# Reordering of work across all five engines around the first Strassen group (g = FIRST) of the graph-attention kernel: sum transposes, layernorm scales, softmax, statistics and the waits between them

A Trainium2 kernel in raw Bass, reviewed for correctness before it was run.

## The reference

~~~python
import numpy as np
import jax
import jax.numpy as jnp
def _softmax(x, axis=-1):
    return jax.nn.softmax(x, axis=axis)
def _gelu(x):
    return jax.nn.gelu(x, approximate=True)
def _silu(x):
    return jax.nn.silu(x)
def _sigmoid(x):
    return jax.nn.sigmoid(x)
def _layernorm(x, axis=-1, eps=1e-05):
    m = jnp.mean(x, axis=axis, keepdims=True)
    v = jnp.var(x, axis=axis, keepdims=True)
    return (x - m) / jnp.sqrt(v + eps)
def _scatter_add(tgt, idx, src, axis=0):
    return tgt.at[idx].add(src)
def _segment_sum(src, seg, n):
    return jax.ops.segment_sum(src, seg, n)
kernel_name = 'mk_adj_preln_d1_adj_r2_e262c9'
def setup_inputs(seed: int=0):
    np.random.seed(seed)
    _w = jnp.asarray
    def _rec_inputs():
        import jax
        import jax.numpy as jnp
        _gk = jax.random.key(seed)
        x = -0.0002422 + 1 * jax.random.normal(jax.random.fold_in(_gk, 1), (64, 128, 512), jnp.float32)
        _w = (1.0 + jnp.arange(128, dtype=jnp.float32)) ** (-0.5)
        _w = _w / _w.mean()
        _pij = jnp.clip(0.03125 * _w[:, None] * _w[None, :], 0.0, 1.0)
        _a = jax.random.uniform(jax.random.fold_in(_gk, 2), (64, 128, 128)) < _pij
        adj = _a.astype(jnp.int32)
        return (x, adj)
    x, adj = _rec_inputs()
    def _L0_gnn_setup():
        import jax, jax.numpy as jnp
        import numpy as np
        IN_DIM = 512
        OUT_DIM = 512
        BATCH = 128
        NUM_OBJS = 100
        key = jax.random.key(seed)
        k1, k2, k3, k4, k5 = jax.random.split(key, 5)
        stdv = 1.0 / np.sqrt(OUT_DIM)
        feature = jax.random.normal(k1, (BATCH, NUM_OBJS, IN_DIM), dtype=jnp.float32)
        graph = jax.random.randint(k2, (BATCH, NUM_OBJS, NUM_OBJS), 0, 2, dtype=jnp.int32)
        weight = jax.random.uniform(k3, (IN_DIM, OUT_DIM), dtype=jnp.float32, minval=-stdv, maxval=stdv)
        wq = jax.random.uniform(k4, (IN_DIM, OUT_DIM), dtype=jnp.float32, minval=-stdv, maxval=stdv)
        wk = jax.random.uniform(k5, (IN_DIM, OUT_DIM), dtype=jnp.float32, minval=-stdv, maxval=stdv)
        return {'feature': feature, 'graph': graph, 'weight': weight, 'wq': wq, 'wk': wk}
    _L0_gnn_all = _L0_gnn_setup()
    _L0_gnn_in = {k: v for k, v in _L0_gnn_all.items() if k in ('weight', 'wq', 'wk')}
    del _L0_gnn_all
    return {'x': x, 'adj': adj, 'L0_gnn_weight': _L0_gnn_in['weight'], 'L0_gnn_wq': _L0_gnn_in['wq'], 'L0_gnn_wk': _L0_gnn_in['wk']}
def reference(x, adj, L0_gnn_weight, L0_gnn_wq, L0_gnn_wk):
    import jax
    import jax.numpy as jnp
    def _L0_gnn_ref(feature, graph, weight, wq, wk):
        import jax, jax.numpy as jnp
        import numpy as np
        IN_DIM = 512
        OUT_DIM = 512
        BATCH = 128
        NUM_OBJS = 100
        output = jnp.einsum('bni,io->bno', feature, weight)
        q = jnp.einsum('bni,io->bno', feature, wq)
        k = jnp.einsum('bni,io->bno', feature, wk)
        alpha = jnp.einsum('bno,bmo->bnm', q, k)
        alpha = jnp.maximum(alpha, 0.0) * (graph != 0).astype(alpha.dtype)
        alpha = jax.nn.softmax(alpha, axis=1)
        return jnp.einsum('bnm,bmo->bno', alpha, output)
    h = jnp.maximum(_layernorm(x, axis=-1), 0.0)
    x = x + _L0_gnn_ref(h, adj, L0_gnn_weight, L0_gnn_wq, L0_gnn_wk)
    return x
_drawn_inputs = setup_inputs
def setup_inputs(seed=0):
    import zlib
    import numpy as np
    out = dict(_drawn_inputs(seed))
    spreads = {}
    factors = {}
    for name, (base, spread) in spreads.items():
        noise = np.random.default_rng([zlib.crc32(name.encode()), seed]).standard_normal(out[name].shape)
        drawn = base * np.exp(spread * noise) if base else spread * noise
        out[name] = jnp.asarray(drawn.astype(out[name].dtype))
    for name, factor in factors.items():
        out[name] = (out[name] * factor).astype(out[name].dtype)
    return out
~~~

## The kernel before

This version passed the check below.

Parts that the change does not touch are left out, as marked.

~~~python
import concourse.bass as bass
from concourse import mybir
from contextlib import ExitStack
def graph_attention_kernel(nc, x, adj, weight, wq, wk, out):
    F32, F16, BF16, I32 = mybir.dt.float32, mybir.dt.float16, mybir.dt.bfloat16, mybir.dt.int32
    ALU = mybir.AluOpType
    ACT = mybir.ActivationFunctionType
    AX = mybir.AxisListType
    B, N, D = x.shape
    K = D // N
    GB = 4
    G = B // GB
    HG, HD, HK = GB // 2, D // 2, K // 2
    UNROLL = 4
    LAST = G - 1
    FIRST = 2
    LOOPED = FIRST + 1
    TURNS = (LAST - 2 - LOOPED) // UNROLL
    REST = range(LOOPED + TURNS * UNROLL, LAST)
    SCALE_STEPS = 12
    KEY_SCALED, QUERY_SCALED, M_SCALED, W_SCALED = 3, 6, 7, 11
    W_SHIFT = 12
    WARM = 6
    PARTS = (2, 3)
    EPS = 1e-5
    H_SCALE = 2.0 ** 10
    W_TOP = 2.0 ** 13
    T_SCALE = 2.0 ** 15 / (H_SCALE * D * W_TOP)
    P_SCALE = 2.0 ** 14
    EXP_MASK = 0x7F800000
    INV_BITS = float(0x7F000000)
    assert N == 128 and D == 512 and B % GB == 0 and TURNS > 1 and len(REST) >= 2 and LAST % 2
    def later(g):
        return not (isinstance(g, int) and g == 0)
    S1, S2, S3, S4 = range(4)
    T1, T2, T3, T4 = range(4)
    N_P1, N_P5, N_P2, N_P6, N_P7, N_P3, N_P4 = range(1, 8)
    OPERANDS = {N_P1: ((0, 0), (0, 0)), N_P2: ((0, 1), (1, 0)), N_P3: (S4, (1, 1)), N_P4: ((1, 1), T4),
                N_P5: (S1, T1), N_P6: (S2, T2), N_P7: (S3, T3)}
    def made(g, n):
        return 7 * g + (n - 7 * FIRST)
    def made_v(g, n):
        if isinstance(g, int) and g == LAST and n in (N_P2, N_P6):
            n = N_P2 + N_P6 - n
        return made(g, n)
    def done(g, n):
        return 2 * g + (n - 2 * FIRST)
    def sums(g, n):
        return 4 * g + (n - 4 * FIRST)
    def whole(g, n):
        return 4 * g + n
# ... lines 52 to 55 left out
    with ctx:
        def sb(name, shape, dt):
            return ctx.enter_context(nc.sbuf_tensor(name, shape, dt))
        def pb(name, shape, dt):
            return ctx.enter_context(nc.psum_tensor(name, shape, dt))
        def sem(name):
            return ctx.enter_context(nc.semaphore(name))
# ... lines 63 to 121 left out
        W, QUERY, KEY = range(3)
        w_scale, key_scale, query_scale = (scale_of[:, i:i + 1] for i in (W, KEY, QUERY))
        m_factor = W_TOP / (4 * D)
        M_BACK = m_factor / 2.0 ** (2 * W_SHIFT)
# ... lines 126 to 137 left out
        TA, TB, TE, VA, VB, VE, FREE = range(7)
        M_BANK = [bank[k][:] for k in range(K)]
        def t_bank(g):
            return [bank[k][:] for k in (TB, TE, FREE, TA)] if g == 1 else M_BANK
        def v_bank(g):
            return [bank[k][:] for k in ((TB, TE, TA, FREE) if g == 1 else (VB, VE, FREE, TA))]
        def out_bank(g):
            if isinstance(g, int) and g == 0:
                return [bank[VB][:], bank[VE][:], bank[VA][:], s_flat]
            if isinstance(g, int) and g == LAST:
                return [bank[TB][:], bank[TE][:], bank[TA][:], bank[FREE][:]]
            return [bank[FREE][:], s_flat, bank[TA][:], bank[FREE][:]]
        last_half = [bank[FREE][:, :HD], s_flat[:, :HD]]
        wT_bank = [bank[k][:].rearrange("p (k n) -> p k n", k=K) for k in (VB, VE, VA, TE)]
# ... lines 152 to 199 left out
        t_split = sem("t_split")
        v_split = sem("v_split")
        out_filled = sem("out_filled")
        out_read = sem("out_read")
# ... lines 204 to 237 left out
        def _(sp):
# ... lines 239 to 242 left out
            def transpose_mask(g):
                s = g % 2
                sp.wait_ge(mask_made, g + 1)
                if g >= 2:
                    sp.wait_ge(scores_read, g - 1)
                sp.dma_start_transpose(maskT[:, s], mask[:, s].rearrange("p b m -> p (b m)")).then_inc(maskT_landed[s], 16)
            def transpose_first(i, b, n):
                sp.wait_ge(h_hi_made, b + n)
                sp.dma_start_transpose(hT_hi[:, 0, b:b + n].rearrange("p b k n -> p (b k) n"),
                                       hn_hi[:, 0, b:b + n].rearrange("p b d -> p (b d)")).then_inc(hT0_hi_landed[i], 16)
                sp.wait_ge(h_split, b + n)
                sp.dma_start_transpose(hT_lo[:, 0, b:b + n].rearrange("p b k n -> p (b k) n"),
                                       hn_lo[:, 0, b:b + n].rearrange("p b d -> p (b d)")).then_inc(hT0_lo_landed[i], 16)
            def transpose_part(dst, src, s, f, landed):
                sp.dma_start_transpose(dst[:, s, f:f + GB].rearrange("p b k n -> p (b k) n"),
                                       src[:, s, f:f + GB].rearrange("p b d -> p (b d)")).then_inc(landed[s], 16)
            def transpose_h(g):
                if g >= 2:
                    sp.wait_ge(scores_filled, g - 1)
                sp.wait_ge(h_hi_made, GB * (g + 1))
                transpose_part(hT_hi, hn_hi, g % 2, 0, hT_landed)
                sp.wait_ge(h_split, GB * (g + 1))
                transpose_part(hT_lo, hn_lo, g % 2, 0, hT_landed)
            def transpose_sums(g):
                sp.wait_ge(s_hi_made, sums(g, 4))
                transpose_part(hT_hi, hn_hi, g % 2, GB, sT_landed)
                sp.wait_ge(s_split, sums(g, 4))
                transpose_part(hT_lo, hn_lo, g % 2, GB, sT_landed)
            def store(g):
                for b in range(GB):
                    sp.wait_ge(out_read, GB * g + b + 1)
                    sp.dma_start(out_dram[:, g * GB + b:g * GB + b + 1, :],
                                 x_sb[:, g % UNROLL, b:b + 1]).then_inc(stored[g % UNROLL], 16)
            def period(g):
                if g + 1 < G:
                    transpose_h(g + 1)
                    transpose_sums(g + 1)
                store(g - 1)
                if g + 3 < G:
                    sp.wait_ge(stored[(g - 1) % UNROLL], 16 * GB * ((g - 1) // UNROLL + 1))
                    load_x(g + 3)
                if g + 1 < G:
                    transpose_mask(g + 1)
                if g + 3 < G:
                    load_adj(g + 3)
            for r in (0, 2):
                sp.dma_start(wk_sb[:, r], wk[r * N:(r + 1) * N, :]).then_inc(wk_loaded[r], 16)
            for r in range(K):
                sp.dma_start(wq_sb[:, r], wq[r * N:(r + 1) * N, :]).then_inc(wq_loaded[r], 16)
            for b in (0, HG):
                sp.dma_start(x_sb[:, 0, b:b + HG], x_dram[:, b:b + HG, :]).then_inc(x0_loaded[b // HG], 16)
            for k in (0, HK):
                sp.dma_start(w_sb[:, k:k + HK], weight.rearrange("(k p) d -> p k d", p=N)[:, k:k + HK]).then_inc(w_loaded[k // HK], 16)
            load_adj(0)
            load_x(1)
            load_adj(1)
            load_x(2)
            transpose_first(0, 0, 1)
            transpose_first(1, 1, 1)
            transpose_first(2, 2, 2)
            transpose_h(1)
            transpose_mask(0)
            load_adj(2)
            transpose_mask(1)
            load_adj(3)
# ... lines 308 to 323 left out
        def _(pool):
# ... lines 325 to 364 left out
                nc.gpsimd.tensor_tensor(s32[:, S1], quadrant(1, 0), quadrant(1, 1), ALU.add).then_inc(s_made, 1)
            def sum_s3(g):
                nc.gpsimd.tensor_tensor(s32[:, S3], quadrant(0, 0), quadrant(1, 0), ALU.subtract).then_inc(s_made, 1)
            def sum_s2(g):
                pool.wait_ge(s_made, sums(g, 1))
                nc.gpsimd.tensor_tensor(s32[:, S2], s32[:, S1], quadrant(0, 0), ALU.subtract).then_inc(s_made, 1)
            def sum_s4(g):
                pool.wait_ge(s_made, sums(g, 3))
                nc.gpsimd.tensor_tensor(s32[:, S4], quadrant(0, 1), s32[:, S2], ALU.subtract).then_inc(s_made, 1)
            def lo_of_sum(g, s, n, f):
                pool.wait_ge(s_hi_made, sums(g, n + 1))
                low = hn_lo[:, s, GB + f].rearrange("p (b d) -> p b d", b=HG)
                high = hn_hi[:, s, GB + f].rearrange("p (b d) -> p b d", b=HG)
                nc.gpsimd.tensor_tensor(low, s32[:, f], high, ALU.subtract).then_inc(s_split, 1)
            def sums_of_h(g, s):
                lo_of_h(g, s, 0)
                lo_of_h(g, s, 1)
                sum_s1(g)
                sum_s3(g)
                lo_of_h(g, s, 2)
                lo_of_h(g, s, 3)
                sum_s2(g)
                sum_s4(g)
            def lows_of_sums(g, s, scales=None):
                for n, f in enumerate((S1, S3, S2, S4)):
                    if n == 3 and scales is not None:
                        layernorm_scales(scales)
                    lo_of_sum(g, s, n, f)
            def period(g, j):
                layernorm_scales(g + 2)
                sums_of_h(g + 2, j % 2)
                lows_of_sums(g + 2, j % 2)
            pool.wait_ge(consts_made, 5)
            def lo_of_wk(k):
                pool.wait_ge(wk_scaled_made, k + 1)
                pool.wait_ge(wk_hi_made, k + 1)
                nc.gpsimd.tensor_tensor(wk_lo[:, k], wk_scaled[:, k], wk_hi[:, k], ALU.subtract).then_inc(wk_lo_pool, 1)
            lo_of_wk(0)
            lo_of_wk(1)
            first_scales(0, 0)
            lo_of_wk(2)
            first_scales(0, 1)
            for b in range(GB):
                lo_of_h(0, 0, b)
            pool.wait_ge(w_split, K)
            nc.gpsimd.tensor_tensor(wt32[:, T1], w_sb[:, 0:HK, HD:], w_sb[:, 0:HK, :HD], ALU.subtract).then_inc(wt_summed, 1)
            nc.gpsimd.tensor_tensor(wt32[:, T3], w_sb[:, HK:, HD:], w_sb[:, 0:HK, HD:], ALU.subtract).then_inc(wt_summed, 1)
            first_scales(1, 0)
            pool.wait_ge(wt_summed, 1)
            nc.gpsimd.tensor_tensor(wt32[:, T2], w_sb[:, HK:, HD:], wt32[:, T1], ALU.subtract).then_inc(wt_summed, 1)
            pool.wait_ge(wt_summed, 3)
            nc.gpsimd.tensor_tensor(wt32[:, T4], w_sb[:, HK:, :HD], wt32[:, T2], ALU.subtract).then_inc(wt_summed, 1)
            first_scales(1, 1)
            for b in range(GB):
                lo_of_h(1, 1, b)
            layernorm_scales(2)
            pool.wait_ge(m_copied, K)
            nc.gpsimd.tensor_tensor(mt32[:, T1], m32[:, 0:HK, HD:], m32[:, 0:HK, :HD], ALU.subtract).then_inc(mt_summed, 1)
            nc.gpsimd.tensor_tensor(mt32[:, T3], m32[:, HK:, HD:], m32[:, 0:HK, HD:], ALU.subtract).then_inc(mt_summed, 1)
            pool.wait_ge(mt_summed, 1)
            nc.gpsimd.tensor_tensor(mt32[:, T2], m32[:, HK:, HD:], mt32[:, T1], ALU.subtract).then_inc(mt_summed, 1)
            pool.wait_ge(mt_summed, 3)
            nc.gpsimd.tensor_tensor(mt32[:, T4], m32[:, HK:, :HD], mt32[:, T2], ALU.subtract).then_inc(mt_summed, 1)
            lo_of_h(2, 0, 0)
            lo_of_h(2, 0, 1)
            sum_s1(2)
            sum_s3(2)
            lo_of_h(2, 0, 2)
            lo_of_h(2, 0, 3)
            sum_s2(2)
            sum_s4(2)
            lows_of_sums(2, 0, scales=3)
            sums_of_h(3, 1)
            lows_of_sums(3, 1, scales=FIRST + 2)
            sums_of_h(FIRST + 2, FIRST % 2)
            lows_of_sums(FIRST + 2, FIRST % 2)
            with pool.Fori(0, TURNS) as i:
                for j in range(LOOPED, LOOPED + UNROLL):
                    period(i * UNROLL + j, j)
            for g in REST:
                if g + 2 < G:
                    period(g, g)
            pool.wait_ge(inv_made, G)
            nc.gpsimd.tensor_tensor(last_p32, exps[:], row_inv[:].unsqueeze(2).to_broadcast([N, GB, N]),
                                    ALU.mult).then_inc(last_p, 1)
            pool.wait_ge(out_filled, GB * LAST)
            pool.wait_ge(last_p, 1)
            for c in (slice(0, 2), slice(2, 3), slice(3, 4)):
                pool.wait_ge(p_hi_made, GB * LAST + c.stop)
                nc.gpsimd.tensor_tensor(p_lo[:, c], last_p32[:, c], p_hi[:, c],
                                        ALU.subtract).then_inc(p_split, c.stop - c.start)
            for f in range(2):
                pool.wait_ge(out_scaled, f + 1)
                o = x_sb[:, LAST % UNROLL, 1, HD * f:HD * (f + 1)]
                nc.gpsimd.tensor_tensor(o, o, last_out[:, HD * f:HD * (f + 1)], ALU.add).then_inc(last_added, 1)
        @block.scalar
        def _(act):
            for r in (1, 3):
                act.dma_start(wk_sb[:, r], wk[r * N:(r + 1) * N, :]).then_inc(wk_loaded[r], 16)
            def normalise_h(g, s, b):
                act.wait_ge(rstd_made, 2 * g + 1 + b // HG if isinstance(g, int) and g < 2 else g + 3)
                if isinstance(g, int) and g <= FIRST:
                    if g > 0:
                        act.wait_ge(h_split, GB * (g - 1) + b + 1)
# ... lines 469 to 472 left out
            def hi_of_h(g, s, b, turns=0, sum_turns=0):
                act.wait_ge(h_made, GB * g + b + 1)
                if b == 0 and not (isinstance(turns, int) and turns == 0):
                    act.wait_ge(hT_landed[s], 2 * 16 * turns)
                if b == 0 and not (isinstance(sum_turns, int) and sum_turns == 0):
                    act.wait_ge(sT_landed[s], 2 * 16 * sum_turns)
                nc.scalar.activation(hn_hi[:, s, b], h[:, b], ACT.Copy).then_inc(h_hi_made, 1)
# ... lines 480 to 491 left out
            def copy_p1_t(g):
                act.wait_ge(t_filled, made(g, N_P1))
                act.wait_ge(t_split, 4 * g)
                if isinstance(g, int) and g == FIRST:
                    act.wait_ge(v_split, GB + 1)
                nc.scalar.activation(bank[TB][:], bank[TA][:], ACT.Copy).then_inc(t_copied, 1)
            def copy_p5_t(g):
                act.wait_ge(t_filled, made(g, N_P5))
                nc.scalar.activation(p5_t, bank[TE][:], ACT.Copy).then_inc(t_copied, 1)
            def copy_p1_v(g):
                act.wait_ge(v_filled, made_v(g, N_P1))
                act.wait_ge(v_split, 4 * g)
                nc.scalar.activation(bank[VB][:], bank[VA][:], ACT.Copy).then_inc(v_copied, 1)
            def copy_p5_v(g):
                act.wait_ge(v_filled, made_v(g, N_P5))
                nc.scalar.activation(p5_v, bank[VE][:], ACT.Copy).then_inc(v_copied, 1)
            def hi_of_t11(g):
                act.wait_ge(scores_filled, g)
                act.wait_ge(t_filled, made(g, N_P2))
                nc.scalar.activation(t_quadrant(0, 0), t_view(bank[TA][:]), ACT.Copy, scale=T_SCALE).then_inc(t_hi, 1)
            def hi_of_t22(g):
                act.wait_ge(t_summed, done(g, 2))
# ... lines 514 to 545 left out
                nc.scalar.activation(v_hi[:, b], v_bank(g)[b], ACT.Copy, scale=T_SCALE).then_inc(v_hi_made, 1)
            def hi_of_whole_t(g, c):
                act.wait_ge(whole_t, whole(g, c + 1))
                if later(g):
                    act.wait_ge(scores_filled, g)
                nc.scalar.activation(tT_hi[:, c], t_bank(g)[c].rearrange("p (b n) -> p b n", b=GB), ACT.Copy,
                                     scale=T_SCALE).then_inc(t_hi, 1)
            def hi_of_p(g, graphs=range(GB)):
                act.wait_ge(inv_made, g + 1)
                if later(g):
                    act.wait_ge(out_filled, GB * g)
                for b in graphs:
                    nc.scalar.activation(p_hi[:, b], exps[:, b], ACT.Copy, scale=row_inv[:, b:b + 1]).then_inc(p_hi_made, 1)
            def period(i, j, nxt2=True):
                g = i * UNROLL + j
                s2 = (j + 2) % UNROLL
                def hi_of_h2(b):
                    hi_of_h(g + 2, j % 2, b, turn(i, j), sum_turn(i, j))
                copy_p1_t(g)
                if isinstance(g, int) and g == FIRST:
                    hi_of_sum(3, 1, 0, S1)
                    exponentials(g - 1)
                    copy_p5_t(g)
                    hi_of_p(g - 1)
                    copy_p1_v(g)
                    hi_of_sum(3, 1, 1, S3)
                    hi_of_t11(g)
                    copy_p5_v(g)
                    hi_of_sum(3, 1, 2, S2)
                    hi_of_sum(3, 1, 3, S4)
                else:
                    exponentials(g - 1)
                    copy_p5_t(g)
                    copy_p1_v(g)
                    copy_p5_v(g)
                    hi_of_p(g - 1)
                    hi_of_t11(g)
                if nxt2:
                    normalise_h(g + 2, s2, 0)
                    normalise_h(g + 2, s2, 1)
                    hi_of_h2(0)
                    normalise_h(g + 2, s2, 2)
                hi_of_v11(g)
                if nxt2:
                    hi_of_h2(1)
                    normalise_h(g + 2, s2, 3)
                    hi_of_h2(2)
                hi_of_t22(g)
                hi_of_t12(g)
                if nxt2:
# ... lines 596 to 633 left out
            def copy_m(k):
                act.wait_ge(m_split, k + 1)
                nc.scalar.activation(m32[:, k], M_BANK[k], ACT.Copy,
                                     scale=m_scale[:] if k not in PARTS else M_BACK).then_inc(m_copied, 1)
            act.wait_ge(scale_step, W_SCALED)
            for k in range(K):
                nc.scalar.activation(w_hi[:, k], w_sb[:, k], ACT.Copy, scale=w_scale).then_inc(w_hi_made, 1)
            for k in range(K):
                act.wait_ge(m_filled, k + 1)
                nc.scalar.activation(m_hi[:, k], M_BANK[k], ACT.Copy,
                                     scale=m_scale[:] if k not in PARTS else M_BACK).then_inc(m_hi_made, 1)
            for k in range(K - 1):
                copy_m(k)
# ... lines 647 to 675 left out
            normalise_h(2, 2, 3)
            hi_of_p(0)
            act.wait_ge(hT0_hi_landed[2], 16)
            act.wait_ge(hT0_lo_landed[2], 16)
# ... lines 680 to 703 left out
            hi_of_h(3, 1, 3)
            period(0, FIRST)
            with act.Fori(0, TURNS) as i:
                for j in range(LOOPED, LOOPED + UNROLL):
# ... lines 708 to 713 left out
            copy_p1_v(LAST)
            hi_of_p(LAST - 1)
            hi_of_t11(LAST)
            copy_p5_v(LAST)
# ... lines 718 to 721 left out
            hi_of_v11(LAST)
            hi_of_p(LAST, range(HG + 1))
            hi_of_v12(LAST)
            hi_of_v22(LAST)
            hi_of_p(LAST, range(HG + 1, GB))
            hi_of_v21(LAST)
            act.wait_ge(s_split, sums(LAST, 4))
# ... lines 729 to 736 left out
        def _(vec):
            def stats(g, s, loads, b):
                if b == 0:
                    vec.wait_ge(x_loaded[s], 16 * (loads - (s == 0)))
                    if later(g):
                        vec.wait_ge(rstd_made, 2 if isinstance(g, int) and g == 1 else g + 2)
                nc.vector.bn_stats(raw_stats[:, b], x_sb[:, s, b]).then_inc(stats_taken, 1)
            def mean_variance(g, b):
# ... lines 745 to 747 left out
            def v_quadrant(dst, p, q):
                return dst[:, HG * p:HG * (p + 1), HD * q:HD * (q + 1)]
            def lo_of_t(g, n, src, p, q):
                vec.wait_ge(t_hi, 4 * g + n + 1)
                nc.vector.scalar_tensor_tensor(t_quadrant(tT_lo, p, q), src.rearrange("p (c b n) -> p c b n", c=HK, b=HG),
                                               T_SCALE, t_quadrant(tT_hi, p, q), ALU.mult, ALU.subtract).then_inc(t_split, 1)
            def lo_of_v(g, n, src, p, q):
                vec.wait_ge(v_hi_made, 4 * g + n + 1)
                nc.vector.scalar_tensor_tensor(v_quadrant(v_lo, p, q), src.rearrange("p (b d) -> p b d", b=HG),
                                               T_SCALE, v_quadrant(v_hi, p, q), ALU.mult, ALU.subtract).then_inc(v_split, 1)
            def sum_x_t(g):
                vec.wait_ge(t_filled, made(g, N_P6))
                vec.wait_ge(t_copied, done(g, 2))
# ... lines 761 to 771 left out
            def make_mask(g, s, loads):
                vec.wait_ge(adj_loaded[s], 16 * loads)
                if not isinstance(g, int) or g > 1:
                    vec.wait_ge(maskT_landed[s], 16 * (loads - 1))
                nc.vector.tensor_scalar(mask[:, s], adj_sb[:, s], 0.0, None, ALU.not_equal).then_inc(mask_made, 1)
            def softmax_shift(g, s, loads):
                vec.wait_ge(scores_filled, g + 1)
# ... lines 779 to 786 left out
                nc.vector.tensor_scalar(shift_max[:], row_max[:], s_unscale[:], -1.0, ALU.mult,
                                        ALU.mult).then_inc(shift_made, 1)
            def softmax_sum(g):
                vec.wait_ge(exp_made, GB * g + GB)
                nc.vector.tensor_scalar(row_sum_s[:], row_sum[:], 1.0 / P_SCALE, None,
                                        ALU.mult).then_inc(sum_scaled, 1)
                vec.wait_ge(sum_scaled, g + 1)
                if later(g):
                    vec.wait_ge(p_hi_made, GB * g)
                nc.vector.reciprocal(row_inv[:], row_sum_s[:]).then_inc(inv_made, 1)
            def lo_of_p(g):
                for b in range(GB):
                    vec.wait_ge(p_hi_made, GB * g + b + 1)
                    nc.vector.scalar_tensor_tensor(p_lo[:, b], exps[:, b], row_inv[:, b:b + 1], p_hi[:, b], ALU.mult,
                                                   ALU.subtract).then_inc(p_split, 1)
            def residual(g, s, b):
                vec.wait_ge(out_filled, GB * g + b + 1)
                nc.vector.scalar_tensor_tensor(x_sb[:, s, b], out_bank(g)[b], out_unscale[:], x_sb[:, s, b],
                                               ALU.mult, ALU.add).then_inc(out_read, 1)
            def lo_of_whole_v(g, b):
                vec.wait_ge(v_hi_made, GB * g + b + 1)
                nc.vector.scalar_tensor_tensor(v_lo[:, b], v_bank(g)[b], T_SCALE, v_hi[:, b], ALU.mult,
                                               ALU.subtract).then_inc(v_split, 1)
            def lo_of_whole_t(g, c):
                vec.wait_ge(t_hi, K * g + c + 1)
                nc.vector.scalar_tensor_tensor(tT_lo[:, c], t_bank(g)[c].rearrange("p (b n) -> p b n", b=GB), T_SCALE,
                                               tT_hi[:, c], ALU.mult, ALU.subtract).then_inc(t_split, 1)
            def lo_of_mt(f):
                vec.wait_ge(mt_hi_made, f + 1)
                nc.vector.tensor_tensor(mt_lo[:, f], mt32[:, f], mt_hi[:, f], ALU.subtract).then_inc(mt_split, 1)
            def period(i, j, nxt=True, nxt2=True):
                g = i * UNROLL + j
                def stats2(b):
                    stats(g + 2, (j + 2) % UNROLL, i + (j + 2) // UNROLL + 1, b)
                if isinstance(g, int) and g == FIRST:
                    softmax_shift(1, 1, 1)
                    lo_of_whole_v(1, 3)
                    lo_of_mt(2)
                    softmax_sum(1)
                    lo_of_mt(3)
                    lo_of_p(1)
                    stats2(0)
                    stats2(1)
                    lo_of_t(g, 0, bank[TA][:], 0, 0)
                    sum_x_t(g)
                    stats2(2)
                    stats2(3)
                    vec.wait_ge(stats_taken, GB * (g + 2) + GB)
                    for b in range(GB):
                        mean_variance(g + 2, b)
                    residual(1, 1, 0)
                    sum_x_v(g)
                else:
                    softmax_shift(g - 1, (j + 1) % 2, i * (UNROLL // 2) + (j + 1) // 2)
                    if nxt2:
                        stats2(0)
                        stats2(1)
                    softmax_sum(g - 1)
                    if nxt2:
                        stats2(2)
                        stats2(3)
                        vec.wait_ge(stats_taken, GB * (g + 2) + GB)
                    if nxt:
                        make_mask(g + 1, (j + 1) % 2, i * (UNROLL // 2) + (j + 1) // 2 + 1)
                    if nxt2:
                        for b in range(GB):
                            mean_variance(g + 2, b)
                    lo_of_p(g - 1)
                    lo_of_t(g, 0, bank[TA][:], 0, 0)
                    sum_x_t(g)
                    sum_x_v(g)
                    residual(g - 1, (j - 1) % UNROLL, 0)
                for b in range(1, GB):
                    residual(g - 1, (j - 1) % UNROLL, b)
                if isinstance(g, int) and g == FIRST:
                    make_mask(3, 1, 2)
                sum_c22_t(g)
                lo_of_v(g, 0, bank[VA][:], 0, 0)
                sum_c22_v(g)
                lo_of_t(g, 1, c22_t, 1, 1)
                lo_of_t(g, 2, bank[TE][:], 0, 1)
                lo_of_t(g, 3, bank[TB][:], 1, 0)
                lo_of_v(g, 1, c22_v, 1, 1)
                lo_of_v(g, 2, bank[VE][:], 0, 1)
                lo_of_v(g, 3, bank[VB][:], 1, 0)
            def stats_first(b):
                if b % HG == 0:
                    vec.wait_ge(x0_loaded[b // HG], 16)
                nc.vector.bn_stats(raw_stats[:, b], x_sb[:, 0, b]).then_inc(stats_taken, 1)
                vec.wait_ge(stats_taken, b + 1)
                mean_variance(0, b)
            def stats_all(g, s, b):
                stats(g, s, 1, b)
                vec.wait_ge(stats_taken, GB * g + b + 1)
                mean_variance(g, b)
            def lo_of_wt(f):
                vec.wait_ge(wt_hi_made, f + 1)
                nc.vector.scalar_tensor_tensor(wt_lo[:, f], wt32[:, f], w_scale, wt_hi[:, f], ALU.mult,
                                               ALU.subtract).then_inc(wt_split, 1)
# ... lines 886 to 893 left out
            def power(i, n, steps):
# ... lines 895 to 897 left out
                vec.wait_ge(scale_step, steps + 1)
                nc.vector.tensor_scalar(pow2[:, i:i + 1].bitcast(I32), w_top2[:, i:i + 1].bitcast(I32), EXP_MASK, None,
                                        ALU.bitwise_and).then_inc(scale_step, 1)
                vec.wait_ge(scale_step, steps + 2)
# ... lines 902 to 950 left out
            for k in range(K):
                vec.wait_ge(w_hi_made, k + 1)
                nc.vector.scalar_tensor_tensor(w_lo[:, k], w_sb[:, k], w_scale, w_hi[:, k], ALU.mult,
                                               ALU.subtract).then_inc(w_split, 1)
            nc.vector.tensor_scalar(out_unscale[:], pow2[:, W:W + 1], 1.0 / (P_SCALE * H_SCALE * T_SCALE * 2.0 ** W_SHIFT), None,
                                    ALU.mult).then_inc(scale_step, 1)
            stats_all(1, 1, 0)
            stats_all(1, 1, 1)
            for k in range(K):
                vec.wait_ge(m_hi_made, k + 1)
                nc.vector.scalar_tensor_tensor(m_lo[:, k], M_BANK[k], m_scale[:] if k not in PARTS else M_BACK, m_hi[:, k], ALU.mult,
                                               ALU.subtract).then_inc(m_split, 1)
            stats_all(1, 1, 2)
# ... lines 964 to 968 left out
            lo_of_whole_t(0, 0)
            lo_of_whole_v(0, 0)
            lo_of_whole_v(0, 1)
            lo_of_whole_t(0, 1)
            lo_of_whole_v(0, 2)
            lo_of_whole_t(0, 2)
            lo_of_whole_t(0, 3)
            lo_of_wt(0)
            lo_of_wt(1)
            lo_of_whole_v(0, 3)
            vec.wait_ge(scale_step, SCALE_STEPS)
            softmax_shift(0, 0, 1)
            lo_of_wt(2)
            softmax_sum(0)
            lo_of_p(0)
            lo_of_whole_t(1, 0)
            lo_of_whole_t(1, 1)
# ... lines 986 to 993 left out
            make_mask(2, 0, 2)
            lo_of_mt(0)
            lo_of_whole_v(1, 0)
            lo_of_mt(1)
            lo_of_whole_v(1, 1)
            lo_of_wt(3)
            lo_of_whole_v(1, 2)
            period(0, FIRST)
            with vec.Fori(0, TURNS) as i:
                for j in range(LOOPED, LOOPED + UNROLL):
# ... lines 1004 to 1006 left out
            softmax_shift(LAST - 1, (LAST - 1) % 2, (LAST - 1) // 2 + 1)
            softmax_sum(LAST - 1)
            lo_of_p(LAST - 1)
            sum_x_t(LAST)
            lo_of_t(LAST, 0, bank[TA][:], 0, 0)
            sum_c22_t(LAST)
            lo_of_t(LAST, 1, c22_t, 1, 1)
            lo_of_t(LAST, 2, bank[TE][:], 0, 1)
            for b in range(HG):
                residual(LAST - 1, (LAST - 1) % UNROLL, b)
            lo_of_t(LAST, 3, bank[TB][:], 1, 0)
            for b in range(HG, GB):
                residual(LAST - 1, (LAST - 1) % UNROLL, b)
            softmax_shift(LAST, LAST % 2, LAST // 2 + 1)
            sum_x_v(LAST)
            softmax_sum(LAST)
            sum_c22_v(LAST)
            lo_of_v(LAST, 0, bank[VA][:], 0, 0)
            for r in range(HG):
                vec.wait_ge(v_hi_made, 4 * LAST + 2)
                nc.vector.scalar_tensor_tensor(v_lo[:, r, HD:], bank[VE][:, r * HD:(r + 1) * HD], T_SCALE,
                                               v_hi[:, r, HD:], ALU.mult, ALU.subtract).then_inc(v_split, 1)
            lo_of_v(LAST, 2, c22_v, 1, 1)
            for r in range(HG):
                vec.wait_ge(v_hi_made, 4 * LAST + 4)
                nc.vector.scalar_tensor_tensor(v_lo[:, HG + r, :HD], bank[VB][:, r * HD:(r + 1) * HD], T_SCALE,
                                               v_hi[:, HG + r, :HD], ALU.mult, ALU.subtract).then_inc(v_split, 1)
            for b in (0, 2):
                residual(LAST, LAST % UNROLL, b)
# ... lines 1036 to 1041 left out
        def _(pe):
# ... lines 1043 to 1050 left out
            def product_t(s, n, dst, first):
# ... lines 1052 to 1054 left out
                for c in range(HK):
                    o = dst[:, c * HD:(c + 1) * HD].rearrange("p (b n) -> p b n", b=HG)
                    cols = slice(c * N, (c + 1) * N)
                    for k in range(HK):
                        nc.tensor.matmul(o, bh[:, k, cols], ah[:, :, k], start=first and c == 0 and k == 0, stop=False,
                                         skip_group_check=True)
                        nc.tensor.matmul(o, bh[:, k, cols], al[:, :, k], start=False, stop=False, skip_group_check=True)
# ... lines 1062 to 1064 left out
            def product_v(s, n, dst, first):
# ... lines 1066 to 1068 left out
                for r in range(HG):
                    o = dst[:, r * HD:(r + 1) * HD]
                    for k in range(HK):
                        nc.tensor.matmul(o, ah[:, r, k], bh[:, k], start=first and r == 0 and k == 0, stop=False,
                                         skip_group_check=True)
                        nc.tensor.matmul(o, ah[:, r, k], bl[:, k], start=False, stop=False, skip_group_check=True)
# ... lines 1075 to 1077 left out
            def scores(g, s, quadrants=True):
                for b in range(GB):
                    if b % HG == 0:
                        pe.wait_ge(t_split, 4 * g + (3 if quadrants and b == 0 else 4))
                    o = s_bank[:, b]
                    for k in range(K):
# ... lines 1084 to 1096 left out
                pe.wait_ge(scores_read, g + 1)
                product_out(g, 1)
                pe.wait_ge(p_split, GB * g + 3)
                pe.wait_ge(t_split, 4 * g + 5)
                product_out(g, 2)
                pe.wait_ge(p_split, GB * g + 4)
                pe.wait_ge(out_read, GB * g + 1)
                product_out(g, 3)
            def first_use(g, split, f):
                if g == FIRST:
                    pe.wait_ge(split, f + 1)
            def period(i, j):
                g = i * UNROLL + j
                s = j % 2
                pe.wait_ge(hT_landed[s], 2 * 16 * turn(i, j))
                if g == FIRST:
                    pe.wait_ge(v_split, GB + HG + 1)
                product_t(s, N_P1, bank[TA][:], True)
                pe.wait_ge(sT_landed[s], 2 * 16 * sum_turn(i, j))
                if g == FIRST:
                    pe.wait_ge(v_split, GB + HG)
                first_use(g, mt_split, T1)
                product_t(s, N_P5, bank[TE][:], True)
                pe.wait_ge(v_split, 4 * g)
                product_v(s, N_P1, bank[VA][:], True)
                first_use(g, wt_split, T1)
                product_v(s, N_P5, bank[VE][:], True)
                pe.wait_ge(t_copied, done(g, 1))
                product_t(s, N_P2, bank[TA][:], False)
                first_use(g, mt_split, T2)
                product_t(s, N_P6, bank[TB][:], False)
                pe.wait_ge(v_copied, done(g, 1))
                product_v(s, N_P2, bank[VA][:], False)
                first_use(g, wt_split, T2)
                product_v(s, N_P6, bank[VB][:], False)
                outs(g - 1)
                pe.wait_ge(t_summed, done(g, 1))
                first_use(g, mt_split, T3)
                product_t(s, N_P7, bank[TB][:], False)
                pe.wait_ge(v_summed, done(g, 1))
                first_use(g, wt_split, T3)
                product_v(s, N_P7, bank[VB][:], False)
                product_t(s, N_P3, bank[TE][:], False)
                pe.wait_ge(t_summed, done(g, 2))
                first_use(g, mt_split, T4)
                product_t(s, N_P4, bank[TB][:], False)
                product_v(s, N_P3, bank[VE][:], False)
                pe.wait_ge(v_summed, done(g, 2))
                first_use(g, wt_split, T4)
                product_v(s, N_P4, bank[VB][:], False)
                pe.wait_ge(out_read, GB * g - 2)
                scores(g, s)
            def transpose_wk(r):
                pe.wait_ge(wk_loaded[r], 16)
                for k in range(K):
                    last = nc.tensor.transpose(wT_bank[r][:, k], wk_sb[:, r, k * N:(k + 1) * N], ident[:])
                last.then_inc(wkT_filled, 1)
            def transpose_wq(r):
                pe.wait_ge(wq_loaded[r], 16)
# ... lines 1156 to 1271 left out
            pe.wait_ge(hT_landed[1], 2 * 16)
            pe.wait_ge(v_split, GB - 1)
            for c in range(K):
                if c == K - 1:
                    pe.wait_ge(v_split, GB)
                whole_product_t(1, c)
            pe.wait_ge(scores_read, 1)
# ... lines 1279 to 1285 left out
            scores(1, 1, quadrants=False)
            for g in range(FIRST, LAST):
                period(g // UNROLL, g % UNROLL)
            s, turns, sum_turns = LAST % 2, turn(LAST // UNROLL, LAST % UNROLL), sum_turn(LAST // UNROLL, LAST % UNROLL)
            pe.wait_ge(hT_landed[s], 2 * 16 * turns)
            product_t(s, N_P1, bank[TA][:], True)
            pe.wait_ge(sT_landed[s], 2 * 16 * sum_turns)
            product_t(s, N_P5, bank[TE][:], True)
            pe.wait_ge(v_split, GB * LAST)
            product_v(s, N_P1, bank[VA][:], True)
            pe.wait_ge(t_copied, done(LAST, 1))
            product_t(s, N_P2, bank[TA][:], False)
            product_t(s, N_P6, bank[TB][:], False)
            product_v(s, N_P5, bank[VE][:], True)
# ... lines 1300 to 1316 left out
            for b in range(GB):
                pe.wait_ge(p_split, GB * LAST + max(b + 1, HG))
                pe.wait_ge(v_split, GB * LAST + (2, 3, 5, 6)[b])
                if b < GB - 1:
                    product_out(LAST, b)
# ... lines 1322 to 1326 left out
_INS = ["x", "adj", "L0_gnn_weight", "L0_gnn_wq", "L0_gnn_wk"]
def kernel(**inputs):
# ... lines 1329 to 1334 left out
    for name in _INS:
        a = _np.ascontiguousarray(inputs[name])
        arrays[f"in_{name}"] = a
        args.append(nc.dram_tensor(f"in_{name}", a.shape, _mybir.dt.from_np(a.dtype), kind="ExternalInput").ap())
    shape = inputs["x"].shape
    args.append(nc.dram_tensor("out_h", shape, _mybir.dt.float32, kind="ExternalOutput").ap())
# ... lines 1341 to 1344 left out
~~~

## The change

The change shortens the hand-over from the whole-product groups to the first group computed with seven half-size products. Sync loads group 4's x before it transposes the low parts of group 2's sums, and Pool computes group 4's layernorm scales two sums earlier. Vector moves group 4's statistics ahead of `lo_of_p(1)` and puts off two of the `lo_of_mt` steps until their products need them. Scalar copies P1 of v before `hi_of_p(1)`, and TensorE waits for the last `lo_of_whole_v` only before `outs(1)`, so its v products can start sooner.

~~~diff
--- before.py
+++ after.py
@@ -262,11 +262,12 @@
                 sp.wait_ge(h_hi_made, GB * (g + 1))
                 transpose_part(hT_hi, hn_hi, g % 2, 0, hT_landed)
                 sp.wait_ge(h_split, GB * (g + 1))
                 transpose_part(hT_lo, hn_lo, g % 2, 0, hT_landed)
-            def transpose_sums(g):
+            def transpose_sums_hi(g):
                 sp.wait_ge(s_hi_made, sums(g, 4))
                 transpose_part(hT_hi, hn_hi, g % 2, GB, sT_landed)
+            def transpose_sums_lo(g):
                 sp.wait_ge(s_split, sums(g, 4))
                 transpose_part(hT_lo, hn_lo, g % 2, GB, sT_landed)
             def store(g):
                 for b in range(GB):
@@ -275,13 +276,17 @@
                                  x_sb[:, g % UNROLL, b:b + 1]).then_inc(stored[g % UNROLL], 16)
             def period(g):
                 if g + 1 < G:
                     transpose_h(g + 1)
-                    transpose_sums(g + 1)
+                    transpose_sums_hi(g + 1)
+                    if g > 1:
+                        transpose_sums_lo(g + 1)
                 store(g - 1)
                 if g + 3 < G:
                     sp.wait_ge(stored[(g - 1) % UNROLL], 16 * GB * ((g - 1) // UNROLL + 1))
                     load_x(g + 3)
+                if g == 1:
+                    transpose_sums_lo(2)
                 if g + 1 < G:
                     transpose_mask(g + 1)
                 if g + 3 < G:
                     load_adj(g + 3)
@@ -384,11 +389,11 @@
                 lo_of_h(g, s, 2)
                 lo_of_h(g, s, 3)
                 sum_s2(g)
                 sum_s4(g)
-            def lows_of_sums(g, s, scales=None):
+            def lows_of_sums(g, s, scales=None, scales_at=None):
                 for n, f in enumerate((S1, S3, S2, S4)):
-                    if n == 3 and scales is not None:
+                    if n == scales_at:
                         layernorm_scales(scales)
                     lo_of_sum(g, s, n, f)
             def period(g, j):
                 layernorm_scales(g + 2)
@@ -432,11 +437,11 @@
             lo_of_h(2, 0, 2)
             lo_of_h(2, 0, 3)
             sum_s2(2)
             sum_s4(2)
-            lows_of_sums(2, 0, scales=3)
+            lows_of_sums(2, 0, scales=3, scales_at=3)
             sums_of_h(3, 1)
-            lows_of_sums(3, 1, scales=FIRST + 2)
+            lows_of_sums(3, 1, scales=FIRST + 2, scales_at=1)
             sums_of_h(FIRST + 2, FIRST % 2)
             lows_of_sums(FIRST + 2, FIRST % 2)
             with pool.Fori(0, TURNS) as i:
                 for j in range(LOOPED, LOOPED + UNROLL):
@@ -565,11 +570,11 @@
                 if isinstance(g, int) and g == FIRST:
                     hi_of_sum(3, 1, 0, S1)
                     exponentials(g - 1)
                     copy_p5_t(g)
-                    hi_of_p(g - 1)
                     copy_p1_v(g)
                     hi_of_sum(3, 1, 1, S3)
+                    hi_of_p(g - 1)
                     hi_of_t11(g)
                     copy_p5_v(g)
                     hi_of_sum(3, 1, 2, S2)
                     hi_of_sum(3, 1, 3, S4)
@@ -818,23 +823,22 @@
                 g = i * UNROLL + j
                 def stats2(b):
                     stats(g + 2, (j + 2) % UNROLL, i + (j + 2) // UNROLL + 1, b)
                 if isinstance(g, int) and g == FIRST:
+                    lo_of_whole_v(1, 3)
                     softmax_shift(1, 1, 1)
-                    lo_of_whole_v(1, 3)
-                    lo_of_mt(2)
-                    softmax_sum(1)
-                    lo_of_mt(3)
-                    lo_of_p(1)
                     stats2(0)
                     stats2(1)
-                    lo_of_t(g, 0, bank[TA][:], 0, 0)
-                    sum_x_t(g)
+                    softmax_sum(1)
                     stats2(2)
                     stats2(3)
                     vec.wait_ge(stats_taken, GB * (g + 2) + GB)
                     for b in range(GB):
                         mean_variance(g + 2, b)
+                    lo_of_p(1)
+                    lo_of_mt(2)
+                    lo_of_t(g, 0, bank[TA][:], 0, 0)
+                    sum_x_t(g)
                     residual(1, 1, 0)
                     sum_x_v(g)
                 else:
                     softmax_shift(g - 1, (j + 1) % 2, i * (UNROLL // 2) + (j + 1) // 2)
@@ -858,8 +862,9 @@
                     residual(g - 1, (j - 1) % UNROLL, 0)
                 for b in range(1, GB):
                     residual(g - 1, (j - 1) % UNROLL, b)
                 if isinstance(g, int) and g == FIRST:
+                    lo_of_mt(3)
                     make_mask(3, 1, 2)
                 sum_c22_t(g)
                 lo_of_v(g, 0, bank[VA][:], 0, 0)
                 sum_c22_v(g)
@@ -1116,9 +1121,10 @@
                 if g == FIRST:
                     pe.wait_ge(v_split, GB + HG)
                 first_use(g, mt_split, T1)
                 product_t(s, N_P5, bank[TE][:], True)
-                pe.wait_ge(v_split, 4 * g)
+                if g > FIRST:
+                    pe.wait_ge(v_split, 4 * g)
                 product_v(s, N_P1, bank[VA][:], True)
                 first_use(g, wt_split, T1)
                 product_v(s, N_P5, bank[VE][:], True)
                 pe.wait_ge(t_copied, done(g, 1))
@@ -1128,8 +1134,10 @@
                 pe.wait_ge(v_copied, done(g, 1))
                 product_v(s, N_P2, bank[VA][:], False)
                 first_use(g, wt_split, T2)
                 product_v(s, N_P6, bank[VB][:], False)
+                if g == FIRST:
+                    pe.wait_ge(v_split, 4 * g)
                 outs(g - 1)
                 pe.wait_ge(t_summed, done(g, 1))
                 first_use(g, mt_split, T3)
                 product_t(s, N_P7, bank[TB][:], False)
~~~

## The check

The check is the build for the chip, then a run in the instruction-level simulator with its race detector on. The run must end, and the outputs must be finite and agree with the reference within bounds. The ways it can end:

A. it passes
B. a data race: two accesses to the same memory (SBUF, PSUM or DRAM) that nothing orders, a PSUM bank conflict among them
C. a semaphore race: a wait that different increments can meet, or an increment or clear that is not ordered with a wait and can change what the wait sees
D. deadlock or hang: instructions wait on each other for ever, whether the build finds the cycle, the simulator stops, or the run times out
E. NaN or inf turns up in an output or on the way
F. wrong values: finite, but they differ from the reference by more than the check allows
G. a read of memory that was never written or still holds another tile's data, or an access out of bounds
H. the build refuses the kernel: no space, an operand or instruction that the hardware rules do not allow, or a check of the builder such as low-precision accumulation
I. the chip stops the program with an error

## The review, before the run

Constants: G = 16, FIRST = 2, LAST = 15. The edited branches run once, at g = 2 (g = 1 on Sync). Sync's period indexes the Python list `stored[g % UNROLL]`, so its `g` is an integer and `g > 1` and `g == 1` are build-time tests.

**PSUM, the moved `v_split >= 8`.** This is the riskiest edit. At g = 2 TensorE now writes VA and VE before that wait.
- Group 1's v lies in TB, TE, TA and FREE, so VA and VE hold none of it.
- VA, VE and VB last held `out_bank(0)`, read by `residual(0, ...)`. Those calls must sit in the omitted prologue lines, before `lo_of_whole_v(1, 0)`. TensorE already waits for `GB + HG + 1` = 7 before P1 of t, so Vector is past them.
- TA needs count 7, and that same wait covers it. TE needs 6, which is waited for. TB needs 5, waited for in `copy_p1_t`.
- VB is written first by `copy_p1_v`, which keeps `act.wait_ge(v_split, 4 * g)` = 8.
- FREE is read by `lo_of_whole_v(1, 3)` and rewritten by `product_out(1, 0)`. The new wait for 8 stands directly before `outs(g - 1)`, and it also covers `v_lo[:, 3]`.
- Matmul order and `start` flags are unchanged, so the written-bits evolve as before.

**Sync.** Both transposes of group 2's sums still add 16 each to `sT_landed[0]`, and TensorE and `hi_of_h(4)` wait for the pair. The high transpose of group 4 cannot be issued until Scalar has passed that wait, so no other increment can meet it. `load_x(4)` still follows `stored[0] >= 64`. `store(0)` needs `out_read >= 4`, which comes from prologue work that does not use `sT_landed`.

**Vector.**
- `stats2(0)` waits for x(4) and `rstd_made >= 6`. The count is 4 from the `first_scales` calls, then scales 2 and scales 3. Scalar's `normalise_h(3)` already needs 6 before its period. The wait also protects the statistics of group 3.
- `stats_taken` reaches 20, which equals `GB * 4 + GB`.
- `lo_of_mt(2)` still precedes `sum_x_t`, and P7 needs `mt_split >= 3`. `lo_of_mt(3)` precedes `sum_c22_t`, and P4 needs 4.
- The old order ran both `lo_of_mt` before `lo_of_p(1)`, and `lo_of_mt(2)` even before `softmax_sum(1)`. Nothing visible in Scalar's period before `hi_of_p(1)` makes `mt_hi`, so it should be complete beforehand.

**Pool.** `n == scales_at` is false for None, so the default call is unaffected. `layernorm_scales(4)` now follows `lo_of_sum(3, ..., 0, S1)`. All four sums of group 3 are finished by then, and `lo_of_sum` does not read `h`, so `rstd_made >= 7` still implies that `h` is free. `lo_of_h(3)` waited for all the high parts of group 3, so `normalise_h(3)` has finished with the old scales.

**Cycles.**
- `layernorm_scales(4)` needs `mean_variance(4)`, which follows `softmax_sum(1)`. That needs `exponentials(1)`, which follows `copy_p1_t(2)` and `hi_of_sum(3, 1, 0, S1)`. The latter needs a sum Pool has already made.
- `hi_of_p(1)` now also needs P1 of v. That needs `sT_landed[0]`, hence `s_split >= 4` from `lows_of_sums(2)`. None of this needs `lo_of_p(1)`.
- `hi_of_sum(3, 1, 1, S3)` needs `s_made` = 6, reached before Pool stops for the scales.
- `outs(1)` needs `p_split` and `t_split >= 9`. Vector reaches both without needing `outs(1)`. `residual(1, 1, 0)` comes later.

**Numerics.** The same instructions run on the same operands, so values should not move.

**Least trust:** the omitted allocations. If `mt32`, `mt_hi` or `mt_lo` shares storage with a temporary first written in this period, delaying `lo_of_mt(2)` or `lo_of_mt(3)` would race. The old order did not hold `copy_p5_t(2)` behind either step, nor `copy_p5_v(2)` behind `lo_of_mt(3)`, which excludes most such sharing.

Chances: A 0.82, B 0.07, C 0.02, D 0.05, E 0.005, F 0.015, G 0.01, H 0.005, I 0.005.

Forecast: A

## The result

The version failed with a data race.

~~~text
RaceCondition: Single-core race (core 0)
WRITE(s32) without proper synchronization with prior op READ(s32) which is Pool instruction #88, but this WRITE is only synchronized with Pool instructions through #87.
Prior Instruction I-587 :  PL TensorTensor wait:S[s_hi_made]>=6 out=[dt.float16@hn_lo_set+7168:[[8192, 128], [1, 512]]] in=[dt.float32@s32_set+1024:[[2048, 128], [1, 512]], dt.float16@hn_hi_set+7168:[[8192, 128], [1, 512]]] op=AluOpType.subtract  update:S[s_split]++1
Current Instruction I-598 :  PL TensorTensor out=[dt.float32@s32_set+1024:[[2048, 128], [1, 512]]] in=[dt.float32@h_set:[[2048, 128], [512, 2], [1, 256]], dt.float32@h_set+1024:[[2048, 128], [512, 2], [1, 256]]] op=AluOpType.subtract  update:S[s_made]++1
~~~

## The repair

A later version passed the same check. Against the failing version:

~~~diff
--- before.py
+++ after.py
@@ -435,18 +435,19 @@
             sum_s1(2)
             sum_s3(2)
             lo_of_h(2, 0, 2)
             lo_of_h(2, 0, 3)
             sum_s2(2)
             sum_s4(2)
             lows_of_sums(2, 0, scales=3, scales_at=3)
             sums_of_h(3, 1)
             lows_of_sums(3, 1, scales=FIRST + 2, scales_at=1)
+            pool.wait_ge(s_split, sums(3, 4))
             sums_of_h(FIRST + 2, FIRST % 2)
             lows_of_sums(FIRST + 2, FIRST % 2)
             with pool.Fori(0, TURNS) as i:
                 for j in range(LOOPED, LOOPED + UNROLL):
                     period(i * UNROLL + j, j)
             for g in REST:
                 if g + 2 < G:
                     period(g, g)
             pool.wait_ge(inv_made, G)
@@ -859,18 +860,19 @@
                     lo_of_t(g, 0, bank[TA][:], 0, 0)
                     sum_x_t(g)
                     sum_x_v(g)
                     residual(g - 1, (j - 1) % UNROLL, 0)
                 for b in range(1, GB):
                     residual(g - 1, (j - 1) % UNROLL, b)
                 if isinstance(g, int) and g == FIRST:
                     lo_of_mt(3)
                     make_mask(3, 1, 2)
+                    vec.wait_ge(mt_split, 4)
                 sum_c22_t(g)
                 lo_of_v(g, 0, bank[VA][:], 0, 0)
                 sum_c22_v(g)
                 lo_of_t(g, 1, c22_t, 1, 1)
                 lo_of_t(g, 2, bank[TE][:], 0, 1)
                 lo_of_t(g, 3, bank[TB][:], 1, 0)
                 lo_of_v(g, 1, c22_v, 1, 1)
                 lo_of_v(g, 2, bank[VE][:], 0, 1)
                 lo_of_v(g, 3, bank[VB][:], 1, 0)
~~~

## Which parts matter

Each of these was run through the same check:

- only the part of the repair at lines 444 to 444 (from `sums_of_h(FIRST + 2, FIRST % 2)`) of the failing version: failed with a data race ("RaceCondition: Single-core race (core 0) / WRITE(spare) without proper synchronization with prior op READ(spare) which is DVE instruction #136, but this WRITE is only synchronized with DVE instructions through #132. / Prior Instruction I-2332 : DVE TensorTensor wait:S[mt_hi_made]>=4 out=[dt.float16@mt_lo_set+1536:[[2048, 128], [1, 512]]] in=[dt.float32@spare_set+1536:[[2048, 128], [1, 512]], dt.float16@mt_hi_set+1536:[[2048, 128], [1, 512]]] op=AluOpType.subtract  update:S[mt_split]++1")
- only the part of the repair at lines 868 to 868 (from `sum_c22_t(g)`) of the failing version: failed with a data race, as before

## Why

**The reported race.** The message names `s32_set+1024`, which is the third slice of 512, so `s32[:, S3]`. The prior instruction waits for `s_hi_made` >= 6. With `sums(g, n)` = 4g + n - 8, the wait `sums(g, n + 1)` equals 6 for g = 3 and n = 1. So the reader, Pool #88, is `lo_of_sum` of group 3 for S3. The writer subtracts two quadrants of `h` into the same slice: this is `sum_s3(4)`, from `sums_of_h(FIRST + 2, FIRST % 2)`.

`sum_s3` contains no wait. The read must therefore be ordered by some earlier wait on Pool. The only chain in view runs through the scales:

- `layernorm_scales(4)` on Pool brings `rstd_made` to 7.
- Scalar's `normalise_h(4)` waits for g + 3 = 7, and `hi_of_h` follows it.
- Pool's `lo_of_h(4, ...)` needs that result. The bodies of `layernorm_scales` and `lo_of_h` are left out, so these two links are inferred.

Such a chain orders only the Pool instructions up to `layernorm_scales(4)`. Before the change the scales stood at n == 3, after the reads of S1, S3 and S2. `scales_at=1` puts them between the reads of S1 and S3. The last instruction of the scales is then #87 and the read of S3 is #88, which is exactly the "through #87" of the message.

The other slices stay covered. S1 is read before the scales. `sum_s2(4)` waits for `s_made` >= 9, the increment of `sum_s1(4)`, which follows all of group 3's reads. `sum_s4(4)` waits for 11. Only S3 was exposed.

**A second race.** With only the Pool wait added, the check reports a write to `spare` against DVE #136, a read at `spare_set+1536` that updates `mt_split`. That is `lo_of_mt(3)`, so `mt32` lies in `spare`. The three `residual` calls before it are #133 to #135, which makes #132 the end of `sum_x_v(2)`. The late write was ordered only that far. The old order ran `lo_of_mt(3)` before `lo_of_p(1)`, well ahead of `sum_x_v`. The change put it after the residuals.

**The repair.** `pool.wait_ge(s_split, sums(3, 4))` waits for 8. In the code shown only `lo_of_sum` increments `s_split`, four times per group, so 8 means that groups 2 and 3 have finished reading `s32`. `vec.wait_ge(mt_split, 4)` means that all four `lo_of_mt` have finished, before `sum_c22_t` and what follows it. Both waits name the readers' own increments, so they create the missing order and do not hide it from the check.

The part runs show that both are needed. The Pool wait alone leaves the race on `spare`, and the Vector wait alone fails as before. The repair has no other line.

The rest of the change needed no repair: the split transposes on Sync, the moved `hi_of_p(1)`, TensorE's moved wait for `v_split` and the moved statistics all stand in the version that passes.

**Not settled.** The instruction that writes `spare` is not printed. Since a wait on Vector before `sum_c22_t` cures it, `sum_c22_t` or `sum_c22_v` is likely. Putting the scales back at n == 3 should also remove the `s32` race (not run).

## On a chip

For `s32` probably only the checker objects: the Trainium skill, "GPSIMD Engine Reference", says that each Q7 core serves the same 16 partitions of every instruction and starts the next one when its share is finished, so the core that read a partition of `s32[:, S3]` is the one that later overwrites it. For `spare` nothing shown settles it, since the writing instruction is not printed.

## The review in hindsight

The reported race was missed in the Pool paragraph: "All four sums of group 3 are finished by then, and `lo_of_sum` does not read `h`, so `rstd_made >= 7` still implies that `h` is free." This asks only what the moved scales release for `h`. It does not ask what else their increment had ordered. `lo_of_sum` reads `s32[:, f]`, and `sum_s3` rewrites `s32[:, S3]` with no wait of its own. Both lines are printed. Listing the writers and readers of `s32`, and asking which wait on Pool follows the read of S3, would have shown that no printed wait covers it once the scales precede that read.

The second race was named rightly under "Least trust": `mt32` sharing storage with a temporary, and `lo_of_mt(3)` delayed. The aliasing itself is in omitted lines. It was then played down because the old order "excludes most such sharing", but that argument covers only `copy_p5_t` and `copy_p5_v`. The c22 temporaries, produced soon after the new place of `lo_of_mt(3)`, were not excluded. B got 0.07, and the forecast was A.

## What to carry to other kernels

When an instruction that increments a semaphore moves earlier on its engine, list every later instruction whose order rested on that increment: what used to precede it and now follows it has lost that cover, and another must be found or added. Check buffers read and rewritten by the same engine too, since the race detector here demanded a wait between two Pool instructions. When a read is put off, look for later writers of the same storage under any name, and wait on the reader's own counter before them. One reported race does not mean there is only one: here each wait alone still failed.
